# A change to a kernel

A Trainium2 kernel in raw Bass. Each change is traced through the code before it is run; then its result is given, and at the end why.

## The inputs

From the reference program:

~~~python
kernel_name = 'mk_gnn_resnorm_d1_gnn_r64_c692fb'
_drawn_inputs = setup_inputs
def setup_inputs(seed: int=0):
    np.random.seed(seed)
    _w = jnp.asarray
    def _rec_inputs():
        import jax
        import jax.numpy as jnp
        _gk = jax.random.key(seed)
        x = -0.000202 + 1 * jax.random.normal(jax.random.fold_in(_gk, 1), (50000, 64), jnp.float32)
        src = jax.random.randint(jax.random.fold_in(_gk, 2), (25000,), 0, 50000, jnp.int32)
        dst = jnp.minimum((50000 * jax.random.uniform(jax.random.fold_in(_gk, 3), (25000,)) ** 2.0).astype(jnp.int32), 49999)
        _o = jnp.argsort(dst, stable=True)
        src = src[_o]
        dst = dst[_o]
        edge_attr_64 = -6.74381e-05 + 0.999835 * jax.random.normal(jax.random.fold_in(_gk, 12), (25000, 64), jnp.float32)
        edge_type_10 = jax.random.randint(jax.random.fold_in(_gk, 13), (25000,), 0, 10, jnp.int32)
        return (x, src, dst, edge_attr_64, edge_type_10)
    x, src, dst, edge_attr_64, edge_type_10 = _rec_inputs()
    def _L0_gnn_setup():
        import jax, jax.numpy as jnp
        import numpy as np
        NEG_SLOPE = 0.01
        N_NODES = 100000
        N_EDGES = 1250000
        N_REL = 10
        D = 64
        key = jax.random.key(seed)
        ks = jax.random.split(key, 8)
        return {'nfeat': jax.random.normal(ks[0], (N_NODES, D), dtype=jnp.float32), 'efeat': jax.random.normal(ks[1], (N_EDGES, D), dtype=jnp.float32), 'relation_weight': jax.random.normal(ks[2], (N_REL, D, D), dtype=jnp.float32) * (1.0 / np.sqrt(D)), 'res_fc_w': jax.random.normal(ks[3], (D, D), dtype=jnp.float32) * (1.0 / np.sqrt(D)), 'res_fc2_w': jax.random.normal(ks[4], (D, D), dtype=jnp.float32) * (1.0 / np.sqrt(D)), 'src': jax.random.randint(ks[5], (N_EDGES,), 0, N_NODES, dtype=jnp.int32), 'dst': jnp.sort(jax.random.randint(ks[6], (N_EDGES,), 0, N_NODES, dtype=jnp.int32)), 'etype': jax.random.randint(ks[7], (N_EDGES,), 0, N_REL, dtype=jnp.int32)}
    _L0_gnn_all = _L0_gnn_setup()
    _L0_gnn_in = {k: v for k, v in _L0_gnn_all.items() if k in ('relation_weight', 'res_fc_w', 'res_fc2_w')}
    del _L0_gnn_all
    return {'x': x, 'src': src, 'dst': dst, 'edge_attr_64': edge_attr_64, 'edge_type_10': edge_type_10, 'L0_gnn_relation_weight': _L0_gnn_in['relation_weight'], 'L0_gnn_res_fc_w': _L0_gnn_in['res_fc_w'], 'L0_gnn_res_fc2_w': _L0_gnn_in['res_fc2_w']}
def setup_inputs(seed=0):
    import zlib
    import numpy as np
    out = dict(_drawn_inputs(seed))
    spreads = {}
    factors = {}
    for name, (base, spread) in spreads.items():
        noise = np.random.default_rng([zlib.crc32(name.encode()), seed]).standard_normal(out[name].shape)
        drawn = base * np.exp(spread * noise) if base else spread * noise
        out[name] = jnp.asarray(drawn.astype(out[name].dtype))
    for name, factor in factors.items():
        out[name] = (out[name] * factor).astype(out[name].dtype)
    return out
~~~

## The kernel

This version passes the check below. Parts that the changes do not touch are left out, as marked.

~~~python
from contextlib import ExitStack
import concourse.bass as bass
from concourse import mybir
ALU = mybir.AluOpType
ACT = mybir.ActivationFunctionType
AX = mybir.AxisListType
F32 = mybir.dt.float32
I32 = mybir.dt.int32
P = 128
DMA = 16
COLS = 8
QUAD = 4
BIG = 3.0e38
NONE = 1.0e30
FAR = 1 << 20
SLOPE = 0.01
EPS = 1e-5
RX = 13
RT = 2
RM = 4
RE = 3
RS = 4
RI = 4
RZ = 6
RO = 3
RW = 12
def wait(eng, sem, value):
    if value > 0:
        eng.wait_ge(sem, value)
def gnn_resnorm(nc, x, src, dst, eattr, etype, relw, resw, resw2, out):
    N, D = x.shape
    E = src.shape[0]
    R = relw.shape[0]
    T = -(-E // P)
    NS = -(-T // COLS)
    DR = 512 // D
    DB = P * DR
    ND = -(-N // DB)
    PL = (N - (ND - 1) * DB) // DR
    PL0 = PL // DMA * DMA
    LASTC = E - (P - 1) * T
    A0 = (P - 1) // DMA * DMA
    assert D == 64 and T % QUAD == 0 and (N - (ND - 1) * DB) % DR == 0 and 0 < LASTC < T and T - LASTC <= E
    def cols(s):
        return min(COLS, T - s * COLS)
    def groups(s):
        return cols(s) // QUAD
    G_BEFORE = [0]
    for s in range(NS):
        G_BEFORE.append(G_BEFORE[-1] + groups(s))
    Q_BEFORE = [2 * n for n in G_BEFORE]
    C_BEFORE = [QUAD * n for n in G_BEFORE]
    def tiles(s):
        return [d for d in range(3 * s + 3, 3 * s + 6) if 0 <= d < ND]
    LAST = NS + 3
    TR_DENSE, TR_PAIR, tr_uses = {}, {}, 0
    for s in range(-1, LAST + 1):
        for d in tiles(s)[0:1]:
            TR_DENSE[d], tr_uses = tr_uses, tr_uses + 1
        if 0 <= s - 2 < NS:
            for g in range(groups(s - 2)):
                TR_PAIR[s - 2, g], tr_uses = tr_uses, tr_uses + 1
        for d in tiles(s)[1:3]:
            TR_DENSE[d], tr_uses = tr_uses, tr_uses + 1
    ROW_BLOCKS = list(range(6, 26, 4))
    CHUNK = 8
    PER_STEP = 4
    def columns(s):
        return [(j, side) for j in range(cols(s)) for side in range(2) if not (s in ROW_BLOCKS and (j, side) == (cols(s) - 1, 1))]
    E_NEED, e_count = [], [0] * RE
    for s in range(NS):
        e_count[s % RE] += (3 if s * COLS < LASTC else 2) * DMA
        E_NEED.append(e_count[s % RE])
    hist = nc.dram_tensor("hist", [P * T, D], F32).ap()
    typ_d = nc.dram_tensor("typ_d", [T, P], F32).ap()
    with ExitStack() as ctx:
        def sb(name, shape, dt=F32):
            return ctx.enter_context(nc.sbuf_tensor(name, shape, dt))
        def ps(name, shape):
            return ctx.enter_context(nc.psum_tensor(name, shape, F32))
        def sem(name):
            return ctx.enter_context(nc.semaphore(name))
        def sems(name, n):
            return [sem(f"{name}{i}") for i in range(n)]
        ident = sb("ident", [P, P])
        before = sb("before", [P, P])
        ones2 = sb("ones2", [P, 2])
        eps_t = sb("eps_t", [P, 1])
        w_rel = sb("w_rel", [P, R, D])
        res_rows = sb("res_rows", [D, 3 * D])
        bd_cat = sb("bd_cat", [P, 2, P])
        bd_both = sb("bd_both", [P, P])
        ends_i = sb("ends_i", [P, 2, T], I32)
        next_i = sb("next_i", [P, 2], I32)
        type_i = sb("type_i", [P, T], I32)
        type_f = sb("type_f", [P, T])
        type_T = sb("type_T", [P, 2, P])
        dst_f0 = sb("dst_f0", [P, T + 1])
        dst_f = sb("dst_f", [P, T + 1])
        same = sb("same", [P, T])
        start = sb("start", [P, T])
        row_i = sb("row_i", [P, T], I32)
        inf_f = sb("inf_f", [P, T + 1])
        sel = sb("sel", [P, T])
        scr = sb("scr", [P, T])
        m_all = sb("m_all", [P, T + 1])
        s_all = sb("s_all", [P, T + 1])
        pbase = sb("pbase", [P, 1])
        fix = sb("fix", [P, 16])
        fix_i = sb("fix_i", [P, 2], I32)
        row_ids = sb("row_ids", [1, len(ROW_BLOCKS), P], I32)
        xsd = sb("xsd", [P, RX, COLS, 2, D])
        typ = sb("typ", [P, RT, COLS * P])
        xm = sb("xm", [P, RM, COLS * P])
        ea = sb("ea", [P, RE, COLS, D])
        es = sb("es", [P, RS, COLS, D])
        g_t = sb("g_t", [P, 512])
        prod = sb("prod", [P, 512])
        wx = sb("wx", [P, COLS, D])
        delta = sb("delta", [P, 2, 2, COLS])
        wd = sb("wd", [P, 2, 2, COLS])
        rs = sb("rs", [P, 2, COLS])
        x_in = sb("x_in", [P, RI, 512])
        dT = sb("dT", [P, 2, 512])
        rd = sb("rd", [P, 2, 512])
        sqd = sb("sqd", [P, 2, 512])
        zd = sb("zd", [P, RZ, 512])
        zsd = sb("zsd", [P, DR])
        o_t = sb("o_t", [P, RO, 512])
        ssq = sb("ssq", [P, 2, 4, COLS])
        sd = sb("sd", [P, 2, 4, COLS])
        rstd = sb("rstd", [P, 2, 4, COLS])
        h_t = sb("h_t", [P, COLS, D])
        uw = sb("uw", [P, COLS, 2, D])
        uwT = sb("uwT", [P, 2, 512])
        l12 = sb("l12", [P, COLS, 2, D])
        zf = sb("zf", [P, COLS, D])
        zs = sb("zs", [P, COLS])
        zcf = sb("zcf", [P, 2, COLS, D])
        sqf = sb("sqf", [P, COLS, D])
        out_r = sb("out_r", [P, RW, COLS, D])
        msk = sb("msk", [P, P])
        off = sb("off", [P, P])
        xfix = sb("xfix", [P, D])
        es_end = sb("es_end", [P, D])
        out_fix = sb("out_fix", [P, D])
        xT_ps = ps("xT_ps", [P, COLS * P])
        t_ps = ps("t_ps", [P, 512])
        h_ps = ps("h_ps", [P, 512])
        tr_ps = ps("tr_ps", [P, 512])
        y_ps = ps("y_ps", [P, 1024])
        s_ps = ps("s_ps", [P, 512])
        YQ = 256
        consts, ident_done, before_done, pbase_done = sem("consts"), sem("ident_done"), sem("before_done"), sem("pbase_done")
        ends_in, type_in, next_in, w_in = sem("ends_in"), sem("type_in"), sem("next_in"), sem("w_in")
        next_set, resT, typeT_done, typeT_out, typ_saved = (
            sem("next_set"), sem("resT"), sem("typeT_done"), sem("typeT_out"), sem("typ_saved"))
        dst_cast, dst_masked, last_done, setup_w, setup_t, setup_d, setup_m = (
            sem("dst_cast"), sem("dst_masked"), sem("last_done"), sem("setup_w"), sem("setup_t"), sem("setup_d"), sem("setup_m"))
        gathered = sems("gathered", RX)
        rows_in, ids_in = sems("rows_in", len(ROW_BLOCKS)), sem("ids_in")
        typ_in = sems("typ_in", RT)
        e_in = sems("e_in", RE)
        x_loaded = sems("x_loaded", RI)
        hist_stored = sems("hist_stored", RS)
        o_stored = sems("o_stored", RO)
        scattered = sems("scattered", RW)
        xT_done, masked, quad_done, eadd_done = sem("xT_done"), sem("masked"), sem("quad_done"), sem("eadd_done")
        tanh_done, prod_done, att_done, max_done = sem("tanh_done"), sem("prod_done"), sem("att_done"), sem("max_done")
        sub_done, delta_done, exp_done, wx_done = sem("sub_done"), sem("delta_done"), sem("exp_done"), sem("wx_done")
        chain_done, den_done, frec_done = sem("chain_done"), sem("den_done"), sem("frec_done")
        tr_in, tr_out, y_done, relu_done = sem("tr_in"), sem("tr_out"), sem("y_done"), sem("relu_done")
        zadd_done, zsum_done, zmid_done, dsq_done, dred_done = (
            sem("zadd_done"), sem("zsum_done"), sem("zmid_done"), sem("dsq_done"), sem("dred_done"))
        sqrt_done, rec_done, dmul_done = sem("sqrt_done"), sem("rec_done"), sem("dmul_done")
        h_done, uw_done, y12_done, pf_done = sem("h_done"), sem("uw_done"), sem("y12_done"), sem("pf_done")
        l_done, z1_done, z2_done, fsum_done, fsub_done = sem("l_done"), sem("z1_done"), sem("z2_done"), sem("fsum_done"), sem("fsub_done")
        fsq_done, red2_done, fmul_done, xfix_done = sem("fsq_done"), sem("red2_done"), sem("fmul_done"), sem("xfix_done")
        fx_pe, fx_v, fx_act, end_in, fix_out = sem("fx_pe"), sem("fx_v"), sem("fx_act"), sem("end_in"), sem("fix_out")
        def turn(n, ring):
            return n // ring + 1
        def x_parts(d):
            if d < ND - 1:
                return [(0, P)]
            return [(0, PL0), (PL0, PL)] if 0 < PL0 < PL else [(0, PL)]
        def x_need(d):
            return (turn(d, RI) + len(x_parts(d)) - 1) * DMA
        def o_need(k):
            mine = [d for d in range(ND) if d % RO == k]
            return sum(len(x_parts(d)) for d in mine) * DMA
        block = ctx.enter_context(nc.Block())
        @block.sync
        def _(sp):
            def table(dram, tile, done):
                rows = dram[0:(P - 1) * T].rearrange("(p c) -> p c", c=T)
                sp.dma_start(tile[0:A0, 0:T], rows[0:A0, :]).then_inc(done, DMA)
                sp.dma_start(tile[A0:P - 1, 0:T], rows[A0:P - 1, :]).then_inc(done, DMA)
                sp.dma_start(tile[P - 1:P, 0:LASTC], dram[(P - 1) * T:E].rearrange("(a c) -> a c", a=1)).then_inc(done, DMA)
                sp.dma_start(tile[P - 1:P, LASTC:T], dram[0:T - LASTC].rearrange("(a c) -> a c", a=1)).then_inc(done, DMA)
            table(src, ends_i[:, 0, :], ends_in)
            table(dst, ends_i[:, 1, :], ends_in)
            def load_x(d):
                if not 0 <= d < ND:
                    return
                if d >= RI:
                    sp.wait_ge(tr_in, TR_DENSE[d - RI] + 1)
                for a, b in x_parts(d):
                    sp.dma_start(x_in[a:b, d % RI, :], x[d * DB + a * DR:d * DB + b * DR, :].rearrange("(p j) f -> p (j f)", j=DR)
                                 ).then_inc(x_loaded[d % RI], DMA)
            def store_o(d):
                sp.wait_ge(dmul_done, d + 1)
                for a, b in x_parts(d):
                    sp.dma_start(out[d * DB + a * DR:d * DB + b * DR, :].rearrange("(p j) f -> p (j f)", j=DR), o_t[a:b, d % RO, :]
                                 ).then_inc(o_stored[d % RO], DMA)
            load_x(0)
            for n, w in enumerate([resw, resw, resw2]):
                sp.dma_start(res_rows[:, n * D:(n + 1) * D], w[:, :]).then_inc(w_in, DMA)
            table(etype, type_i[:, :], type_in)
            for h in range(2):
                sp.dma_start(w_rel[h * D:(h + 1) * D, :, :], relw.rearrange("r i o -> i r o")).then_inc(w_in, DMA)
            heads = dst[T:(P - 1) * T].rearrange("(p c) -> p c", c=T)
            sp.wait_ge(next_set, 1)
            sp.dma_start(next_i[0:P - 2, :], heads[:, 0:2]).then_inc(next_in, DMA)
            sp.dma_start(next_i[P - 2:P - 1, :], dst[(P - 1) * T:(P - 1) * T + 2].rearrange("(a c) -> a c", a=1)).then_inc(next_in, DMA)
            def load_typ(s):
                if not 0 <= s < NS:
                    return
                wait(sp, masked, (s - RT + 1) * R)
                n = cols(s) * P
                sp.dma_start(typ[:, s % RT, 0:n],
                             typ_d.rearrange("c e -> (c e)")[s * COLS * P:s * COLS * P + n].partition_broadcast(P)
                             ).then_inc(typ_in[s % RT], DMA)
            edge_rows = eattr[0:(P - 1) * T, :].rearrange("(p c) f -> p c f", c=T)
            edge_last = eattr[(P - 1) * T:E, :].rearrange("(a c) f -> a c f", a=1)
            def load_e(s):
                if not 0 <= s < NS:
                    return
                wait(sp, eadd_done, s - RE + 1)
                c0, n = s * COLS, cols(s)
                n2 = min(n, LASTC - c0)
                done = e_in[s % RE]
                sp.dma_start(ea[0:A0, s % RE, 0:n, :], edge_rows[0:A0, c0:c0 + n, :]).then_inc(done, DMA)
                sp.dma_start(ea[A0:P - 1, s % RE, 0:n, :], edge_rows[A0:P - 1, c0:c0 + n, :]).then_inc(done, DMA)
                if n2 > 0:
                    sp.dma_start(ea[P - 1:P, s % RE, 0:n2, :], edge_last[:, c0:c0 + n2, :]).then_inc(done, DMA)
            def store_hist(e):
                sp.wait_ge(chain_done, C_BEFORE[e + 1])
                sp.dma_start(hist.rearrange("(p c) f -> p c f", c=T)[:, e * COLS:e * COLS + cols(e), :],
                             es[:, e % RS, 0:cols(e), :]).then_inc(hist_stored[e % RS], DMA)
            ids = [sp.alloc_register(f"id{i}") for i in range(CHUNK)]
            def load_ids(k):
                c = ROW_BLOCKS[k] * COLS + cols(ROW_BLOCKS[k]) - 1
                every = dst[0:(P - 1) * T].rearrange("(p c) -> c p", c=T)
                sp.dma_start(row_ids[0:1, k, 0:P - 1], every[c:c + 1, :], allow_slow_non_contiguous=True).then_inc(ids_in, DMA)
                last = (P - 1) * T + c if c < LASTC else c - LASTC
                sp.dma_start(row_ids[0:1, k, P - 1:P], dst[last:last + 1].rearrange("(a c) -> a c", a=1)).then_inc(ids_in, DMA)
            def rows_at(n):
                k, part = divmod(n, P // CHUNK)
                if not 0 <= n < len(ROW_BLOCKS) * (P // CHUNK):
                    return
                s, j = ROW_BLOCKS[k], cols(ROW_BLOCKS[k]) - 1
                if part == 0:
                    sp.wait_ge(ids_in, 2 * len(ROW_BLOCKS) * DMA)
                    wait(sp, z2_done, s - RX + 1)
                p0 = part * CHUNK
                sp.load(ids, row_ids[0:1, k, p0:p0 + CHUNK])
                for i in range(CHUNK):
                    node = sp.snap(ids[i], min_val=0, max_val=N - 1)
                    sp.dma_start(xsd[p0 + i:p0 + i + 1, s % RX, j, 1, :], x[bass.DynSlice(node, 1), :]).then_inc(rows_in[k], DMA)
            load_x(1)
            load_x(2)
            load_e(0)
            sp.wait_ge(typeT_out, 2)
            sp.dma_start(typ_d[0:P, :], type_T[:, 0, :]).then_inc(typ_saved, DMA)
            sp.dma_start(typ_d[P:T, :], type_T[0:T - P, 1, :]).then_inc(typ_saved, DMA)
            sp.wait_ge(typ_saved, 2 * DMA)
            load_typ(0)
            load_x(3)
            load_e(1)
            for k in range(len(ROW_BLOCKS)):
                load_ids(k)
            for s in range(-1, LAST + 1):
                d = 3 * s + 3
                load_typ(s + 1 if s >= 0 else NS)
                load_e(s + 2 if s >= 0 else NS)
                rows_at((s - 1) * PER_STEP)
                load_x(d + 4)
                load_x(d + 5)
                rows_at((s - 1) * PER_STEP + 1)
                for n in tiles(s - 1)[0:2]:
                    store_o(n)
                rows_at((s - 1) * PER_STEP + 2)
                load_x(d + 6)
                for n in tiles(s - 1)[2:3]:
                    store_o(n)
                rows_at((s - 1) * PER_STEP + 3)
                if 0 <= s - 1 < NS:
                    store_hist(s - 1)
        @block.gpsimd
        def _(pool):
            pool.wait_ge(consts, 2)
            pool.affine_select(ident[:, :], ident[:, :], [[-1, P]], ALU.not_equal, 1.0, base=0,
                               channel_multiplier=1).then_inc(ident_done, 1)
            pool.affine_select(before[:, :], before[:, :], [[-1, P]], ALU.is_ge, 0.0, base=-1,
                               channel_multiplier=1).then_inc(before_done, 1)
            def gather(s):
                wait(pool, z2_done, s - RX + 1)
                for j, side in columns(s):
                    c = s * COLS + j
                    pool.indirect_dma_start(
                        xsd[:, s % RX, j, side, :], None, x[:, :],
                        bass.IndirectOffsetOnAxis(ap=ends_i[:, side, c:c + 1], axis=0),
                    ).then_inc(gathered[s % RX], DMA)
            pool.wait_ge(ends_in, 8 * DMA)
            gather(0)
            pool.iota(pbase[:, :], [[0, 1]], base=-1, channel_multiplier=T,
                      allow_small_or_imprecise_dtypes=True).then_inc(pbase_done, 1)
            pool.wait_ge(dst_cast, 2)
            pool.affine_select(dst_f[:, :], dst_f0[:, :], [[-1, T + 1]], ALU.is_ge, float(FAR),
                               base=E - 1, channel_multiplier=-T).then_inc(dst_masked, 1)
            for s in range(1, NS):
                gather(s)
            for k in range(RO):
                pool.wait_ge(o_stored[k], o_need(k))
            top = pool.to_reg(N - 1)
            def scatter(s):
                pool.wait_ge(fmul_done, s + 1)
                for j in range(cols(s)):
                    c = s * COLS + j
                    pool.indirect_dma_start(
                        out[:, :], bass.IndirectOffsetOnAxis(ap=row_i[:, c:c + 1], axis=0),
                        out_r[:, s % RW, j, :], None, bounds_check=top, oob_is_err=False,
                    ).then_inc(scattered[s % RW], DMA)
            pool.wait_ge(setup_d, 9)
            for s in range(NS - 6):
                scatter(s)
            for k in range(RS):
                pool.wait_ge(hist_stored[k], len(range(k, NS, RS)) * DMA)
            pool.indirect_dma_start(
                es_end[:, :], None, hist[:, :],
                bass.IndirectOffsetOnAxis(ap=fix_i[:, 0:1], axis=0)).then_inc(end_in, DMA)
            for s in range(NS - 6, NS):
                scatter(s)
            pool.wait_ge(fx_act, 6)
            pool.indirect_dma_start(
                out[:, :], bass.IndirectOffsetOnAxis(ap=fix_i[:, 1:2], axis=0),
                out_fix[:, :], None, bounds_check=top, oob_is_err=False).then_inc(fix_out, DMA)
            for k in range(RW):
                pool.wait_ge(scattered[k], sum(cols(s) for s in range(k, NS, RW)) * DMA)
            pool.wait_ge(fix_out, DMA)
        @block.tensor
        def _(pe):
            pe.wait_ge(ident_done, 1)
            pe.wait_ge(w_in, 5 * DMA)
            pe.transpose(s_ps[:, 0:D], res_rows[:, 0:2 * D], ident[0:D, 0:D])
            pe.transpose(s_ps[:, D:2 * D], res_rows[:, D:3 * D], ident[0:D, 0:D]).then_inc(resT, 1)
            pe.wait_ge(setup_t, 1)
            pe.transpose(y_ps[:, 0:P], type_f[:, 0:P], ident[:, :])
            pe.transpose(y_ps[0:T - P, P:2 * P], type_f[:, P:T], ident[:, :]).then_inc(typeT_done, 1)
            pe.wait_ge(dst_cast, 2)
            pe.matmul(y_ps[:, 512:512 + P], dst_f0[:, T - 1:T].to_broadcast([P, P]), ident[:, :],
                      start=True, stop=True).then_inc(last_done, 1)
            pe.wait_ge(setup_w, 7)
            def turn_in(s):
                pe.wait_ge(gathered[s % RX], sum(len(columns(n)) for n in range(s % RX, s + 1, RX)) * DMA)
                if s in ROW_BLOCKS:
                    pe.wait_ge(rows_in[ROW_BLOCKS.index(s)], P * DMA)
                wait(pe, masked, s * R)
                for j in range(cols(s)):
                    mm = pe.transpose(xT_ps[:, j * P:(j + 1) * P], xsd[:, s % RX, j, :, :].rearrange("p a f -> p (a f)"),
                                      ident[:, :])
                mm.then_inc(xT_done, 1)
            def scores(e):
                pe.wait_ge(prod_done, e + 1)
                wait(pe, delta_done, e)
                if e >= 2:
                    pe.wait_ge(pf_done, Q_BEFORE[e - 1])
                half = cols(e) // 2
                b = (e % 2) * COLS
                for i in range(half):
                    mm = pe.matmul(s_ps[:, b:b + 2 * half].rearrange("p (h i) -> p i h", h=2)[:, i, :],
                                   prod[:, i * P:(i + 1) * P], ones2[:, :], start=True, stop=True)
                mm.then_inc(att_done, 1)
            def add_edges(s):
                pe.wait_ge(e_in[s % RE], E_NEED[s])
                wait(pe, tanh_done, s)
                half = cols(s) // 2
                for i in range(half):
                    for h in range(2):
                        mm = pe.matmul(h_ps[h * D:(h + 1) * D, i * P:(i + 1) * P], ea[:, s % RE, h * half + i, :], ident[:, :],
                                       start=(i == 0), stop=False, skip_group_check=True)
                mm.then_inc(eadd_done, 1)
            def quad(s, r):
                pe.wait_ge(masked, s * R + r + 1)
                if r == 0:
                    wait(pe, prod_done, s)
                b = (s * R + r) % RM
                n = cols(s) // 2 * P
                for h in range(2):
                    pe.matmul(t_ps[h * D:(h + 1) * D, 0:n], w_rel[0:D, r, :], xm[0:D, b, h * n:(h + 1) * n],
                              start=(r == 0), stop=(r == R - 1), skip_group_check=True)
                    mm = pe.matmul(h_ps[(1 - h) * D:(2 - h) * D, 0:n], w_rel[D:P, r, :], xm[D:P, b, (1 - h) * n:(2 - h) * n],
                                   start=False, stop=(r == R - 1), skip_group_check=True)
                mm.then_inc(quad_done, 1)
            def dense_turn(d):
                pe.wait_ge(x_loaded[d % RI], x_need(d))
                wait(pe, tr_out, TR_DENSE[d])
                for j in range(4):
                    mm = pe.transpose(tr_ps[:, j * P:(j + 1) * P], x_in[:, d % RI, j * P:(j + 1) * P], ident[:, :])
                mm.then_inc(tr_in, 1)
            def dense_y(d):
                pe.wait_ge(tr_out, TR_DENSE[d] + 1)
                wait(pe, zadd_done, d)
                for j in range(4):
                    mm = pe.matmul(y_ps[:, j * 2 * P:(j + 1) * 2 * P], dT[:, d % 2, j * P:(j + 1) * P],
                                   bd_cat.rearrange("p k f -> p (k f)"), start=True, stop=True)
                mm.then_inc(y_done, 1)
            def pair_turn(f, g):
                pe.wait_ge(uw_done, f + 1)
                wait(pe, tr_out, TR_PAIR[f, g])
                for j in range(QUAD):
                    mm = pe.transpose(tr_ps[:, j * P:(j + 1) * P], uw[:, g * QUAD + j, :, :].rearrange("p k f -> p (k f)"),
                                      ident[:, :])
                mm.then_inc(tr_in, 1)
            def pair_y(f, q):
                pe.wait_ge(tr_out, TR_PAIR[f, q // 2] + 1)
                wait(pe, pf_done, Q_BEFORE[f] + q)
                wait(pe, delta_done, min(f + 2, NS))
                for j in range(2):
                    k = (q % 2) * 2 + j
                    mm = pe.matmul(s_ps[:, YQ + j * P:YQ + (j + 1) * P], uwT[:, q // 2, k * P:(k + 1) * P], bd_both[:, :],
                                   start=True, stop=True)
                mm.then_inc(y12_done, 1)
# ... lines 434 to 508 left out
        def _(act):
            def tanh(e):
                n = cols(e) // 2 * P
                act.wait_ge(quad_done, (e + 1) * R)
                wait(act, prod_done, e)
                act.activation(g_t[:, 0:n], h_ps[:, 0:n], ACT.Tanh).then_inc(tanh_done, 1)
            def dense_copy(d):
                act.wait_ge(tr_in, TR_DENSE[d] + 1)
                wait(act, zadd_done, d - 1)
                act.copy(dT[:, d % 2, :], tr_ps[:, :]).then_inc(tr_out, 1)
            def dense_relu(d):
                act.wait_ge(y_done, d + 1)
                wait(act, zadd_done, d - 1)
                act.activation(rd[:, d % 2, :].rearrange("p (j f) -> p j f", j=4),
                               y_ps.rearrange("p (j k f) -> p j k f", j=4, k=2)[:, :, 0, :], ACT.Relu,
                               scale=1.0 - SLOPE).then_inc(relu_done, 1)
            def dense_square(d):
                act.wait_ge(zmid_done, d + 1)
                wait(act, dred_done, d - 1)
                act.activation(sqd[:, d % 2, :], zd[:, d % RZ, :], ACT.Square).then_inc(dsq_done, 1)
            def dense_norm(d):
                s = d // 3
                act.wait_ge(rec_done, s + 1)
                wait(act, o_stored[d % RO], d // RO * DMA)
                for j in range(DR):
                    ins = act.activation(o_t[:, d % RO, j * D:(j + 1) * D], zd[:, d % RZ, j * D:(j + 1) * D], ACT.Copy,
                                         scale=rstd[:, s % 2, d % 3, j:j + 1])
                ins.then_inc(dmul_done, 1)
            def weights(e):
                act.wait_ge(delta_done, e + 1)
                wait(act, den_done, e - 1)
                act.activation(wd[:, e % 2, :, 0:cols(e)], delta[:, e % 2, :, 0:cols(e)], ACT.Exp).then_inc(exp_done, 1)
            def weigh(e, g):
                act.wait_ge(exp_done, e + 1)
                wait(act, chain_done, C_BEFORE[e])
                for j in range(g * QUAD, (g + 1) * QUAD):
                    ins = act.activation(wx[:, j, :], xsd[:, e % RX, j, 0, :], ACT.Copy, scale=wd[:, e % 2, 0, j:j + 1])
                ins.then_inc(wx_done, 1)
            def heads(f, g):
                act.wait_ge(frec_done, f + 1)
                wait(act, uw_done, f)
                for j in range(g * QUAD, (g + 1) * QUAD):
                    ins = act.activation(h_t[:, j, :], es[:, f % RS, j, :], ACT.Copy, scale=rs[:, f % 2, j:j + 1])
                ins.then_inc(h_done, 1)
            def pair_copy(f, g):
                act.wait_ge(tr_in, TR_PAIR[f, g] + 1)
                if f > 0:
                    act.wait_ge(y12_done, min(Q_BEFORE[f - 1] + 2 * g + 2, Q_BEFORE[f]))
                act.copy(uwT[:, g, :], tr_ps[:, :]).then_inc(tr_out, 1)
            def pair_out(f, q):
                act.wait_ge(y12_done, Q_BEFORE[f] + q + 1)
                wait(act, z1_done, f)
                act.copy(l12[:, 2 * q:2 * q + 2, :, :],
                         s_ps[:, YQ:YQ + 2 * P].rearrange("p (j k f) -> p j k f", j=2, k=2)).then_inc(pf_done, 1)
            def roots(s):
                wait(act, dred_done, min(ND, 3 * s + 3))
                wait(act, red2_done, min(NS, s - 3))
                wait(act, rec_done, s - 1)
                act.activation(sd[:, s % 2, :, :], ssq[:, s % 2, :, :], ACT.Sqrt, scale=1.0 / D, bias=eps_t[:, 0:1]).then_inc(sqrt_done, 1)
                act.activation(fix[:, 15:16], eps_t[:, 0:1], ACT.Exp)
            def final_square(f):
                act.wait_ge(fsub_done, f + 1)
                wait(act, red2_done, f)
                act.activation(sqf[:, 0:cols(f), :], zcf[:, f % 2, 0:cols(f), :], ACT.Square).then_inc(fsq_done, 1)
            def final_out(f, s):
                act.wait_ge(rec_done, s + 1)
                if f >= RW:
                    act.wait_ge(scattered[f % RW], sum(cols(n) for n in range(f % RW, f, RW)) * DMA)
                for j in range(cols(f)):
                    ins = act.activation(out_r[:, f % RW, j, :], zcf[:, f % 2, j, :], ACT.Copy, scale=rstd[:, s % 2, 3, j:j + 1])
                ins.then_inc(fmul_done, 1)
            act.wait_ge(setup_m, 2)
            for s in range(-1, LAST + 1):
                e, f, l, o = s - 1, s - 2, s - 3, s - 4
                D0, D1, D2 = (n if n in tiles(s) else None for n in (3 * s + 3, 3 * s + 4, 3 * s + 5))
                DP = 3 * s + 2 if 3 * s + 2 in tiles(s - 1) else None
                quarters, done = 2 * groups(f) if 0 <= f < NS else 0, tiles(s - 1)
                if 0 <= e < NS:
                    tanh(e)
                if s == 0:
                    act.wait_ge(xT_done, 1)
                    act.copy(xfix[:, :], xsd[:, 0, 0, 1, :]).then_inc(xfix_done, 1)
                if D0 is not None:
                    dense_copy(D0)
                if 0 <= f < NS:
                    for g in range(groups(f)):
                        heads(f, g)
                if D0 is not None:
                    dense_relu(D0)
                if 0 <= e < NS:
                    weights(e)
                    weigh(e, 0)
                if DP is not None:
                    dense_square(DP)
                if quarters > 0:
                    pair_copy(f, 0)
                if 0 <= e < NS and groups(e) > 1:
                    weigh(e, 1)
                if quarters > 2:
                    pair_copy(f, 1)
                if s >= 0:
                    roots(s)
                if quarters > 0:
                    pair_out(f, 0)
                if D1 is not None:
                    dense_copy(D1)
                for n in done[0:1]:
                    dense_norm(n)
                if quarters > 1:
                    pair_out(f, 1)
                if D0 is not None:
                    dense_square(D0)
                if 0 <= l < NS:
                    final_square(l)
                if D1 is not None:
                    dense_relu(D1)
                if quarters > 2:
                    pair_out(f, 2)
                if D2 is not None:
                    dense_copy(D2)
                for n in done[1:2]:
                    dense_norm(n)
                if quarters > 3:
                    pair_out(f, 3)
                if D1 is not None:
                    dense_square(D1)
                for n in done[2:3]:
                    dense_norm(n)
                if s == NS + 1:
                    act.wait_ge(fx_v, 7)
                    act.activation(before[:, :], off[:, :], ACT.Exp, bias=fix[:, 5:6]).then_inc(fx_act, 1)
                    act.activation(fix[:, 6:7], fix[:, 2:3], ACT.Exp, bias=fix[:, 5:6]).then_inc(fx_act, 1)
                if s == NS + 2:
                    act.wait_ge(fx_pe, 4)
                    act.copy(msk[:, :], xT_ps[:, 512:512 + P]).then_inc(fx_act, 1)
                    act.wait_ge(fx_pe, 5)
                    act.copy(off[:, :], xT_ps[:, 0:P]).then_inc(fx_act, 1)
                if D2 is not None:
                    dense_relu(D2)
                if s == NS + 3:
                    act.wait_ge(fx_v, 21)
                    act.activation(fix[:, 11:12], fix[:, 10:11], ACT.Sqrt, scale=1.0 / D, bias=eps_t[:, 0:1]).then_inc(fx_act, 1)
                    act.wait_ge(fx_v, 22)
                    act.activation(out_fix[:, :], before[:, D:2 * D], ACT.Copy, scale=fix[:, 12:13]).then_inc(fx_act, 1)
                if 0 <= o < NS:
                    final_out(o, s)
        @block.vector
        def _(v):
            v.memset(ident[:, :], 0.0).then_inc(consts, 1)
            v.memset(before[:, :], 1.0).then_inc(consts, 1)
            v.memset(next_i[:, :], FAR).then_inc(next_set, 1)
            v.memset(bd_cat[:, 0, :], 0.0).then_inc(setup_w, 1)
            v.memset(bd_both[:, :], 0.0).then_inc(setup_w, 1)
            v.memset(ones2[:, :], 0.0).then_inc(setup_m, 1)
            v.memset(ssq[:, :, :, :], 1.0)
            v.memset(eps_t[:, :], EPS)
            v.memset(es[:, RS - 1, COLS - 1, :], 0.0)
            v.memset(m_all[:, 0:1], 0.0)
            v.memset(s_all[:, 0:1], 0.0)
            v.memset(start[:, 0:1], -BIG)
            v.memset(inf_f[:, T:T + 1], 0.0)
            v.wait_ge(setup_m, 1)
            v.memset(ones2[0:D, 0:1], 1.0)
            v.memset(ones2[D:P, 1:2], 1.0).then_inc(setup_m, 1)
            v.wait_ge(type_in, 4 * DMA)
            v.tensor_copy(type_f[:, :], type_i[:, :]).then_inc(setup_t, 1)
            v.wait_ge(resT, 1)
            v.wait_ge(setup_w, 2)
            for h in range(2):
                q = slice(h * D, (h + 1) * D)
                v.tensor_copy(bd_cat[q, 0, q], s_ps[q, 0:D]).then_inc(setup_w, 1)
                v.tensor_copy(bd_both[q, q], s_ps[q, D:2 * D]).then_inc(setup_w, 1)
            v.wait_ge(setup_w, 6)
            v.scalar_tensor_tensor(bd_cat[:, 1, :], bd_cat[:, 0, :], SLOPE, ident[:, :], ALU.mult, ALU.add).then_inc(setup_w, 1)
            v.wait_ge(typeT_done, 1)
            v.tensor_copy(type_T[:, 0, :], y_ps[:, 0:P]).then_inc(typeT_out, 1)
            v.tensor_copy(type_T[0:T - P, 1, :], y_ps[0:T - P, P:2 * P]).then_inc(typeT_out, 1)
            v.wait_ge(ends_in, 8 * DMA)
            v.wait_ge(next_in, 2 * DMA)
            v.tensor_copy(dst_f0[:, 0:T], ends_i[:, 1, :]).then_inc(dst_cast, 1)
            v.tensor_copy(dst_f0[:, T:T + 1], next_i[:, 0:1]).then_inc(dst_cast, 1)
            def masks_of_ends():
                v.wait_ge(last_done, 1)
                v.wait_ge(before_done, 1)
                v.wait_ge(dst_cast, 2)
                v.scalar_tensor_tensor(msk[:, :], y_ps[:, 512:512 + P], dst_f0[:, 0:1], before[:, :], ALU.is_equal, ALU.mult).then_inc(setup_m, 1)
                v.wait_ge(setup_m, 3)
                v.tensor_scalar(off[:, :], msk[:, :], -1.0, NONE, ALU.add, ALU.mult).then_inc(setup_m, 1)
            def tables():
                v.wait_ge(dst_masked, 1)
                v.tensor_tensor(same[:, :], dst_f[:, 0:T], dst_f[:, 1:T + 1], ALU.is_equal).then_inc(setup_d, 1)
                v.tensor_scalar(inf_f[:, 0:T], dst_f[:, 0:T], dst_f[:, 0:1], None, ALU.is_equal).then_inc(setup_d, 1)
                v.wait_ge(setup_d, 2)
                v.tensor_scalar(start[:, 1:T], same[:, 0:T - 1], -1.0, BIG, ALU.add, ALU.mult).then_inc(setup_d, 1)
# ... lines 703 to 719 left out
            def mask(s, r):
                n = cols(s) * P
                if r == 0:
                    v.wait_ge(xT_done, s + 1)
                    v.wait_ge(typ_in[s % RT], turn(s, RT) * DMA)
                wait(v, quad_done, s * R + r + 1 - RM)
                v.scalar_tensor_tensor(xm[:, (s * R + r) % RM, 0:n], typ[:, s % RT, 0:n], float(r), xT_ps[:, 0:n],
                                       ALU.is_equal, ALU.mult).then_inc(masked, 1)
            def product(e):
                n = cols(e) // 2 * P
                v.wait_ge(tanh_done, e + 1)
                wait(v, att_done, e)
                v.tensor_tensor(prod[:, 0:n], t_ps[:, 0:n], g_t[:, 0:n], ALU.mult).then_inc(prod_done, 1)
            def score_max(e):
                c, n = e * COLS, cols(e)
                b = (e % 2) * COLS
                v.wait_ge(att_done, e + 1)
                if e == 0:
                    v.wait_ge(setup_d, 3)
                wait(v, max_done, e)
                v.tensor_tensor_scan(m_all[:, c + 1:c + 1 + n], start[:, c:c + n], s_ps[:, b:b + n],
                                     m_all[:, c:c + 1], ALU.add, ALU.max).then_inc(max_done, 1)
            def differences(e):
                c, n = e * COLS, cols(e)
                b = (e % 2) * COLS
                v.wait_ge(max_done, e + 1)
                wait(v, exp_done, e - 1)
                v.tensor_tensor(delta[:, e % 2, 1, 0:n], m_all[:, c:c + n], m_all[:, c + 1:c + 1 + n], ALU.subtract).then_inc(sub_done, 1)
                v.tensor_tensor(delta[:, e % 2, 0, 0:n], s_ps[:, b:b + n], m_all[:, c + 1:c + 1 + n], ALU.subtract)
            def restarts(e):
                c, n = e * COLS, cols(e)
                v.wait_ge(sub_done, e + 1)
                v.tensor_tensor(delta[:, e % 2, 1, 0:n], delta[:, e % 2, 1, 0:n], start[:, c:c + n], ALU.add).then_inc(delta_done, 1)
            def sum_one(e, j):
                if j >= cols(e):
                    return
                c = e * COLS + j
                v.wait_ge(wx_done, G_BEFORE[e] + j // QUAD + 1)
                wait(v, chain_done, c)
                if j == 0 and e >= RS:
                    v.wait_ge(h_done, G_BEFORE[e - RS + 1])
                    v.wait_ge(hist_stored[e % RS], e // RS * DMA)
                old = es[:, e % RS, j - 1, :] if j else es[:, (e - 1) % RS, COLS - 1, :]
                v.scalar_tensor_tensor(es[:, e % RS, j, :], old, wd[:, e % 2, 1, j:j + 1], wx[:, j, :],
                                       ALU.mult, ALU.add).then_inc(chain_done, 1)
            def sums(e):
                c, n = e * COLS, cols(e)
                v.wait_ge(exp_done, e + 1)
                wait(v, den_done, e)
                v.tensor_tensor_scan(s_all[:, c + 1:c + 1 + n], wd[:, e % 2, 1, 0:n], wd[:, e % 2, 0, 0:n],
                                     s_all[:, c:c + 1], ALU.mult, ALU.add).then_inc(den_done, 1)
            def inverse(e):
                c, n = e * COLS, cols(e)
                v.wait_ge(den_done, e + 1)
                if e >= 2:
                    v.wait_ge(h_done, G_BEFORE[e - 1])
                v.reciprocal(rs[:, e % 2, 0:n], s_all[:, c + 1:c + 1 + n]).then_inc(frec_done, 1)
            def dense_add(d):
                v.wait_ge(relu_done, d + 1)
                wait(v, dmul_done, d - RZ + 1)
                v.tensor_tensor(zd[:, d % RZ, :].rearrange("p (j f) -> p j f", j=4), rd[:, d % 2, :].rearrange("p (j f) -> p j f", j=4),
                                y_ps.rearrange("p (j k f) -> p j k f", j=4, k=2)[:, :, 1, :], ALU.add).then_inc(zadd_done, 1)
            def dense_total(d):
                v.wait_ge(zadd_done, d + 1)
                v.tensor_reduce(zsd[:, :], zd[:, d % RZ, :].rearrange("p (j f) -> p j f", f=D), AX.X, ALU.add).then_inc(zsum_done, 1)
            def dense_centre(d):
                v.wait_ge(zsum_done, d + 1)
                z = zd[:, d % RZ, :].rearrange("p (j f) -> p j f", f=D)
                v.scalar_tensor_tensor(z, zsd[:, :].unsqueeze(2).to_broadcast([P, DR, D]), -1.0 / D, z, ALU.mult, ALU.add).then_inc(zmid_done, 1)
            def dense_sum(d):
                v.wait_ge(dsq_done, d + 1)
                wait(v, sqrt_done, d // 3 - 1)
                v.tensor_reduce(ssq[:, d // 3 % 2, d % 3, :], sqd[:, d % 2, :].rearrange("p (j f) -> p j f", f=D), AX.X,
                                ALU.add).then_inc(dred_done, 1)
            def inverse_roots(s):
                v.wait_ge(sqrt_done, s + 1)
                wait(v, fmul_done, s - 5)
                wait(v, dmul_done, min(ND, 3 * (s - 1)))
                v.reciprocal(rstd[:, s % 2, :, :], sd[:, s % 2, :, :]).then_inc(rec_done, 1)
            def pair(f):
                n = cols(f)
                xd = xsd[:, f % RX, 0:n, 1, :]
                v.wait_ge(h_done, G_BEFORE[f + 1])
                if f > 0:
                    v.wait_ge(tr_in, TR_PAIR[f - 1, groups(f - 1) - 1] + 1)
                v.tensor_tensor(uw[:, 0:n, 0, :], h_t[:, 0:n, :], xd, ALU.add)
                v.tensor_tensor(uw[:, 0:n, 1, :], h_t[:, 0:n, :], xd, ALU.mult).then_inc(uw_done, 1)
            def leaky(f):
                n = cols(f)
                v.wait_ge(pf_done, Q_BEFORE[f + 1])
                l = l12[:, 0:n, :, :].rearrange("p j k f -> p (j k f)")
                v.scalar_tensor_tensor(l, l, SLOPE, l, ALU.mult, ALU.max).then_inc(l_done, 1)
            def final_add(f):
                n = cols(f)
                v.wait_ge(l_done, f + 1)
                v.tensor_tensor(zf[:, 0:n, :], l12[:, 0:n, 0, :], l12[:, 0:n, 1, :], ALU.add).then_inc(z1_done, 1)
            def final_add_x(f):
                n = cols(f)
                v.wait_ge(z1_done, f + 1)
                v.tensor_tensor(zf[:, 0:n, :], zf[:, 0:n, :], xsd[:, f % RX, 0:n, 1, :], ALU.add).then_inc(z2_done, 1)
            def final_sum(f):
                n = cols(f)
                v.wait_ge(z2_done, f + 1)
                v.tensor_reduce(zs[:, 0:n], zf[:, 0:n, :], AX.X, ALU.add).then_inc(fsum_done, 1)
            def final_centre(f):
                n = cols(f)
                v.wait_ge(fsum_done, f + 1)
                wait(v, fmul_done, f - 1)
                v.scalar_tensor_tensor(zcf[:, f % 2, 0:n, :], zs[:, 0:n].unsqueeze(2).to_broadcast([P, n, D]), -1.0 / D,
                                       zf[:, 0:n, :], ALU.mult, ALU.add).then_inc(fsub_done, 1)
            def final_squares(f):
                n = cols(f)
                v.wait_ge(fsq_done, f + 1)
                wait(v, sqrt_done, f + 3)
                v.tensor_reduce(ssq[:, f % 2, 3, 0:n], sqf[:, 0:n, :], AX.X, ALU.add).then_inc(red2_done, 1)
            masks_of_ends()
            for s in range(-1, LAST + 1):
                main, e, f, l = 0 <= s < NS, s - 1, s - 2, s - 3
                D0, D1, D2 = (n if n in tiles(s) else None for n in (3 * s + 3, 3 * s + 4, 3 * s + 5))
                DP = 3 * s + 2 if 3 * s + 2 in tiles(s - 1) else None
# ... lines 840 to 980 left out
def kernel(**inputs):
# ... lines 982 to 986 left out
    for name in ["x", "src", "dst", "edge_attr_64", "edge_type_10", "L0_gnn_relation_weight", "L0_gnn_res_fc_w",
# ... lines 988 to 990 left out
        args.append(nc.dram_tensor(f"in_{name}", a.shape, mybir.dt.from_np(a.dtype), kind="ExternalInput").ap())
    args.append(nc.dram_tensor("out", inputs["x"].shape, F32, kind="ExternalOutput").ap())
    gnn_resnorm(nc, *args)
    return run_bass_kernel_spmd(nc, [arrays], core_ids=[0]).results[0]["out"]
~~~

## The check

Each version is built for the chip and then run in the instruction-level simulator with its race detector on. The run must end, and the outputs must be finite and agree with the reference within bounds. A version can fail by a data race, a semaphore race, a deadlock, NaN or inf, wrong values, a read of memory that it has not written, or a refusal by the build. The simulator fills memory that was never written with NaN and refuses most reads of bytes that still belong to an earlier tile. The race detector takes semaphore waits and drains, with what follows from them, as order. Queue order serves between TensorE's matmuls and transposes, except in the row-tile case below; on another engine it does not order a compute instruction's write after an earlier compute instruction's read, whatever the distance. It also counts as data races, when nothing orders them, two engines on one PSUM bank and 32-partition quadrant, reads included; two matmuls from different row tiles of one tiling mode into one bank and quadrant; and two Pool instructions in which different Q7 cores both read or both write the same 16 partitions, the cores being counted from each operand's start partition. A wait on an engine's compute instruction covers its earlier compute instructions. Most reads of SBUF or PSUM bytes last written under another tensor's name are refused, padding included.

## Change 1, to the kernel above

~~~diff
--- before.py
+++ after.py
@@ -65,8 +65,11 @@
     ROW_BLOCKS = list(range(6, 26, 4))
     CHUNK = 8
     PER_STEP = 4
+    ACT_BLOCKS = [12, 21]
+    ACT_CHUNK = 4
     def columns(s):
-        return [(j, side) for j in range(cols(s)) for side in range(2) if not (s in ROW_BLOCKS and (j, side) == (cols(s) - 1, 1))]
+        return [(j, side) for j in range(cols(s)) for side in range(2) if not (s in ROW_BLOCKS and (j, side) == (cols(s) - 1, 1))
+                and not (s in ACT_BLOCKS and (j, side) == (cols(s) - 1, 1))]
     E_NEED, e_count = [], [0] * RE
     for s in range(NS):
         e_count[s % RE] += (3 if s * COLS < LASTC else 2) * DMA
@@ -108,7 +111,7 @@
         pbase = sb("pbase", [P, 1])
         fix = sb("fix", [P, 16])
         fix_i = sb("fix_i", [P, 2], I32)
-        row_ids = sb("row_ids", [1, len(ROW_BLOCKS), P], I32)
+        row_ids = sb("row_ids", [1, len(ROW_BLOCKS + ACT_BLOCKS), P], I32)
         xsd = sb("xsd", [P, RX, COLS, 2, D])
         typ = sb("typ", [P, RT, COLS * P])
         xm = sb("xm", [P, RM, COLS * P])
@@ -158,7 +161,7 @@
         dst_cast, dst_masked, last_done, setup_w, setup_t, setup_d, setup_m = (
             sem("dst_cast"), sem("dst_masked"), sem("last_done"), sem("setup_w"), sem("setup_t"), sem("setup_d"), sem("setup_m"))
         gathered = sems("gathered", RX)
-        rows_in, ids_in = sems("rows_in", len(ROW_BLOCKS)), sem("ids_in")
+        rows_in, ids_in = sems("rows_in", len(ROW_BLOCKS + ACT_BLOCKS)), sem("ids_in")
         typ_in = sems("typ_in", RT)
         e_in = sems("e_in", RE)
         x_loaded = sems("x_loaded", RI)
@@ -249,7 +252,8 @@
                              es[:, e % RS, 0:cols(e), :]).then_inc(hist_stored[e % RS], DMA)
             ids = [sp.alloc_register(f"id{i}") for i in range(CHUNK)]
             def load_ids(k):
-                c = ROW_BLOCKS[k] * COLS + cols(ROW_BLOCKS[k]) - 1
+                s = (ROW_BLOCKS + ACT_BLOCKS)[k]
+                c = s * COLS + cols(s) - 1
                 every = dst[0:(P - 1) * T].rearrange("(p c) -> c p", c=T)
                 sp.dma_start(row_ids[0:1, k, 0:P - 1], every[c:c + 1, :], allow_slow_non_contiguous=True).then_inc(ids_in, DMA)
                 last = (P - 1) * T + c if c < LASTC else c - LASTC
@@ -260,7 +264,7 @@
                     return
                 s, j = ROW_BLOCKS[k], cols(ROW_BLOCKS[k]) - 1
                 if part == 0:
-                    sp.wait_ge(ids_in, 2 * len(ROW_BLOCKS) * DMA)
+                    sp.wait_ge(ids_in, 2 * len(ROW_BLOCKS + ACT_BLOCKS) * DMA)
                     wait(sp, z2_done, s - RX + 1)
                 p0 = part * CHUNK
                 sp.load(ids, row_ids[0:1, k, p0:p0 + CHUNK])
@@ -277,7 +281,7 @@
             load_typ(0)
             load_x(3)
             load_e(1)
-            for k in range(len(ROW_BLOCKS)):
+            for k in range(len(ROW_BLOCKS + ACT_BLOCKS)):
                 load_ids(k)
             for s in range(-1, LAST + 1):
                 d = 3 * s + 3
@@ -363,8 +367,8 @@
             pe.wait_ge(setup_w, 7)
             def turn_in(s):
                 pe.wait_ge(gathered[s % RX], sum(len(columns(n)) for n in range(s % RX, s + 1, RX)) * DMA)
-                if s in ROW_BLOCKS:
-                    pe.wait_ge(rows_in[ROW_BLOCKS.index(s)], P * DMA)
+                if s in ROW_BLOCKS + ACT_BLOCKS:
+                    pe.wait_ge(rows_in[(ROW_BLOCKS + ACT_BLOCKS).index(s)], P * DMA)
                 wait(pe, masked, s * R)
                 for j in range(cols(s)):
                     mm = pe.transpose(xT_ps[:, j * P:(j + 1) * P], xsd[:, s % RX, j, :, :].rearrange("p a f -> p (a f)"),
@@ -577,6 +581,20 @@
                 for j in range(cols(f)):
                     ins = act.activation(out_r[:, f % RW, j, :], zcf[:, f % 2, j, :], ACT.Copy, scale=rstd[:, s % 2, 3, j:j + 1])
                 ins.then_inc(fmul_done, 1)
+            act_ids = [act.alloc_register(f"aid{i}") for i in range(ACT_CHUNK)]
+            def rows_act(n):
+                k, part = divmod(n, P // ACT_CHUNK)
+                if not 0 <= n < len(ACT_BLOCKS) * (P // ACT_CHUNK):
+                    return
+                s, j = ACT_BLOCKS[k], cols(ACT_BLOCKS[k]) - 1
+                if part == 0:
+                    act.wait_ge(ids_in, 2 * len(ROW_BLOCKS + ACT_BLOCKS) * DMA)
+                    wait(act, z2_done, s - RX + 1)
+                p0 = part * ACT_CHUNK
+                act.load(act_ids, row_ids[0:1, len(ROW_BLOCKS) + k, p0:p0 + ACT_CHUNK])
+                for i in range(ACT_CHUNK):
+                    node = act.snap(act_ids[i], min_val=0, max_val=N - 1)
+                    act.dma_start(xsd[p0 + i:p0 + i + 1, s % RX, j, 1, :], x[bass.DynSlice(node, 1), :]).then_inc(rows_in[len(ROW_BLOCKS) + k], DMA)
             act.wait_ge(setup_m, 2)
             for s in range(-1, LAST + 1):
                 e, f, l, o = s - 1, s - 2, s - 3, s - 4
@@ -593,6 +611,8 @@
                 if 0 <= f < NS:
                     for g in range(groups(f)):
                         heads(f, g)
+                rows_act(3 * (s - 1))
+                rows_act(3 * (s - 1) + 1)
                 if D0 is not None:
                     dense_relu(D0)
                 if 0 <= e < NS:
@@ -632,6 +652,7 @@
                     pair_out(f, 3)
                 if D1 is not None:
                     dense_square(D1)
+                rows_act(3 * (s - 1) + 2)
                 for n in done[2:3]:
                     dense_norm(n)
                 if s == NS + 1:
~~~

### Trace

1. The diff, in order.
   - `ACT_BLOCKS = [12, 21]`, `ACT_CHUNK = 4`: new constants. `columns(s)` drops (last column, side 1) for blocks 12 and 21.
   - `row_ids` grows from 5 to 7 rows of 128 int32. `rows_in` grows from 5 to 7 semaphores.
   - `load_ids(k)` takes its step from the joined list and runs for seven k.
   - `rows_at` waits for `ids_in` over seven blocks.
   - `turn_in` waits on `rows_in` for the new blocks too.
   - ScalarE gets `act_ids`, `rows_act(n)` and three calls per step: two after `heads`, one after `dense_square(D1)`. They write `xsd[.., s % RX, j, 1, :]`.

2. Sizes. N = 50000, E = 25000, T = ceil(25000/128) = 196, and NS = 25, with 4 columns in the last step. LASTC = 25000 - 127*196 = 108. Blocks 12 and 21 both have 8 columns, so j = 7 and c = 103 or 175.

3. Does the space still fit? `row_ids` grows from 2560 to 3584 bytes per partition. Adding every `sb` tensor in bytes: everything before `xsd` comes to 21584. `xsd` (53248) brings 74832, `typ` and `xm` 99408, `ea` and `es` 113744, and `g_t` through `rs` 120208. `x_in` through `sqd` brings 140688, `zd`, `zsd` and `o_t` 159152, and the `ssq` group 159920. `h_t` through `sqf` brings 182480, `out_r` 207056, and the rest 208848. The Trainium skill gives about 208 KiB usable. The margin is about 4,000 bytes, so it fits. Two more semaphores fit in the 256 on the core, of which some are reserved.

4. Do the counts for gathered columns agree? For s = 12, `columns(12)` has 15 entries, so Pool adds 15*16 = 240 to `gathered[12]`, and `turn_in(12)` waits for the sum of the same function. Slot 8 holds blocks 8 and 21: 16 + 15 = 31 DMAs, 496 in both places. The counts match.

5. Are the ids written before they are read? `load_ids` issues two DMAs for each of seven k, so `ids_in` reaches 14*16 = 224, and both waits are `2 * 7 * DMA` = 224. For k = 5, c = 103 < 108 and the last id is `dst[24892 + 103]`. For k = 6, c = 175 and the last id is `dst[67]`, the same wrap as in `table`. Partitions 0..126 come from row c of `every`. The values are node ids within 0..49999, inside the snap bounds. All SP waits ahead of `load_ids` concern setup, none of them ScalarE's step 1, so `ids_in` can fill.

6. Is the new `xsd` write legal and exclusive? One row of 256 bytes goes to one partition by a DMA issued from ScalarE. The Trainium skill names ACT as an HWDGE issuer beside SP. Pool no longer writes that (column, side) for these blocks, and 128 DMAs give `rows_in[5 + k]` the 2048 that `turn_in` wants. The bytes each have one writer.

7. Are the previous readers of the slot done? Block 12 uses slot 12 for the first time, and its wait value is 12 - 13 + 1 = 0. Block 21 uses slot 8 after block 8, and part 0 waits for `z2_done` >= 9. `final_add_x(8)` raises it to 9, and that instruction comes after the transposes and `pair(8)`, through the chain that produced `l12`. Column 7 side 1 of block 8 has no later reader in the printed code. The write-after-read is ordered.

8. Can that `z2_done` wait block ScalarE? Part 0 of block 21 is n = 32. With 3*(s-1) + 2 = 32, this is the third call of step 11. Earlier in the same step `final_square(8)` waited for `fsub_done` >= 9, and `final_centre(8)` runs after `fsum_done` 9, hence after `z2_done` 9. The value is already there, so that wait costs nothing.

9. When does each block's last part go out? There are 128/4 = 32 parts per block, n = 0..63 in all.
   - Block 12: s = 1 issues n = 0, 1, 2; s = 2 issues 3, 4, 5; s = 11 issues 30, 31 and then 32. Its last part, n = 31, goes out in step 11. The first ScalarE instruction that needs block 12 is `tanh(12)`, in step 13. This block is early enough.
   - Block 21: n = 32 in step 11; s = 12 issues 33, 34, 35; s = 16 issues 45, 46, 47; s = 21 issues 60, 61, 62; s = 22 issues 63. The last part, n = 63, is accepted because 63 < 64. It carries partitions 124..127.

10. Is n = 63 issued before anything on ScalarE needs block 21? In step 22, e = 21, and the loop body begins:
   `if 0 <= e < NS: tanh(e)`,
   with `act.wait_ge(quad_done, (e + 1) * R)`, that is 22*10 = 220. The calls `rows_act(3 * (s - 1))` stand after `dense_copy` and `heads` of the same step.
   - `quad_done` 220 needs `quad(21, 9)`, which waits `masked` >= 21*10 + 10 = 220.
   - `mask(21, 0)` has `v.wait_ge(xT_done, s + 1)`, which is 22.
   - `xT_done` 22 comes from the last transpose of `turn_in(21)`, which waits `rows_in[6]` >= 2048.
   - By the end of step 21, ScalarE has issued n = 32..62, which is 31 parts of 4 rows: 124 DMAs, 1984. The four missing DMAs lie behind `tanh(21)` in ScalarE's own stream.

11. Could any other queue supply those four rows? `rows_at` on SP indexes only `ROW_BLOCKS` and increments `rows_in[0..4]`. Pool's `columns(21)` leaves the column out. `rows_in[6]` has no other source. Each engine runs one instruction stream, so ScalarE cannot reach n = 63 while `tanh(21)` waits. The order of the left-out PE and VectorE loops does not matter, since the cycle uses only waits inside the printed functions. ScalarE waits on PE, PE on VectorE's masks, VectorE on PE's transpose, and that transpose on ScalarE.

12. Weighing. Space, id loads, slot reuse and counts hold up. The schedule for block 21 starts one part late in step 11 (n = 32 as the third call) and so ends one part late, in step 22, behind the wait that depends on it. This happens on every schedule, and no earlier race or refusal appears in the printed lines. The forecast is that the run stops with `rows_in[6]` at 1984 of 2048.

Verdict before the run: it deadlocks (chance of passing: 3 in 100).

### Result

The version deadlocked.

~~~text
DeadlockException: Deadlock detected!
simulate(): machine quiescent with 5 timeline(s) still parked — deadlock:
  Core 0: DVE waits for PE, PE waits for ACT, ACT waits for DVE.
  Core 0: DVE is stuck at I-16488 (EventSemaphore, just before kernel.py:747): xT_done (Sem169) is 21 and must be >= 22. PE I-9312 (Matmult, kernel.py:374) would add 1, but comes 8 instructions after I-9304, where PE is stuck; 3 more instructions would add to it.
  Core 0: PE is stuck at I-9304 (EventSemaphore, just before kernel.py:374): rows_in6 (Sem139) is 1920 and must be >= 2048. ACT I-13821 (DMACopy, kernel.py:597) would add 16, but comes 33 instructions after I-13774, where ACT is stuck; 7 more instructions would add to it.
  Core 0: ACT is stuck at I-13774 (EventSemaphore, just before kernel.py:544): delta_done (Sem178) is 20 and must be >= 21. DVE I-16504 (TensorTensor, kernel.py:773) would add 1, but comes 10 instructions after I-16488, where DVE is stuck; 4 more instructions would add to it.
  Core 0: SP is stuck at I-5020 (DMACopy, kernel.py:251): chain_done (Sem181) is 160 and must be >= 168. DVE I-16517 (TensorScalarPtr, kernel.py:784) would add 1, but comes 18 instructions after I-16488, where DVE is stuck; 35 more instructions would add to it.
  Core 0: PL is stuck at I-6376 (DMACopy, kernel.py:334): fmul_done (Sem207) is 17 and must be >= 18. ACT I-13852 (Activation, kernel.py:582) would add 1, but comes 48 instructions after I-13774, where ACT is stuck; 7 more instructions would add to it.
~~~

## Trying a fix

Steps 10 and 11 see `rows_act(63)` late, but the ring closes one step sooner. PE's line has `rows_in6` at 1920 of 2048: 120 rows, n = 32..61. ACT has made the first two calls of step 21 and stands in `weights(20)`, wanting `delta_done` 21. DVE reaches that `restarts(20)` only after `mask(21, 0)`, which wants `xT_done` 22, and PE's `turn_in(21)` wants the rows of n = 62 and 63, behind `weights(20)`. The line at fault is `divmod(n, P // ACT_CHUNK)` with one chunk per call. Block 21 starts in step 11, so three chunks per step give only 30 in time. A repair needs a higher rate without an earlier start; two chunks per accepted call supply both.

~~~diff
--- before.py
+++ after.py
@@ -585,5 +585,5 @@
             def rows_act(n):
                 k, part = divmod(n, P // ACT_CHUNK)
-                if not 0 <= n < len(ACT_BLOCKS) * (P // ACT_CHUNK):
+                if not 0 <= k < len(ACT_BLOCKS) or part >= P // (2 * ACT_CHUNK):
                     return
                 s, j = ACT_BLOCKS[k], cols(ACT_BLOCKS[k]) - 1
@@ -591,9 +591,9 @@
                     act.wait_ge(ids_in, 2 * len(ROW_BLOCKS + ACT_BLOCKS) * DMA)
                     wait(act, z2_done, s - RX + 1)
-                p0 = part * ACT_CHUNK
-                act.load(act_ids, row_ids[0:1, len(ROW_BLOCKS) + k, p0:p0 + ACT_CHUNK])
-                for i in range(ACT_CHUNK):
-                    node = act.snap(act_ids[i], min_val=0, max_val=N - 1)
-                    act.dma_start(xsd[p0 + i:p0 + i + 1, s % RX, j, 1, :], x[bass.DynSlice(node, 1), :]).then_inc(rows_in[len(ROW_BLOCKS) + k], DMA)
+                for p0 in range(2 * part * ACT_CHUNK, 2 * (part + 1) * ACT_CHUNK, ACT_CHUNK):
+                    act.load(act_ids, row_ids[0:1, len(ROW_BLOCKS) + k, p0:p0 + ACT_CHUNK])
+                    for i in range(ACT_CHUNK):
+                        node = act.snap(act_ids[i], min_val=0, max_val=N - 1)
+                        act.dma_start(xsd[p0 + i:p0 + i + 1, s % RX, j, 1, :], x[bass.DynSlice(node, 1), :]).then_inc(rows_in[len(ROW_BLOCKS) + k], DMA)
             act.wait_ge(setup_m, 2)
             for s in range(-1, LAST + 1):
~~~

Block 12 now uses n = 0..15, steps 1 to 6, and block 21 n = 32..47, steps 11 to 16, well before `weights(20)`. The first part of block 21 keeps its place and its `z2_done` wait. Each block still has 16 calls of 8 rows, 128 DMAs, 2048 in its semaphore; buffers and registers are unchanged. What remains is a second fault in steps 22 onward, which the stopped run never reached; the printed waits show none. Chance of passing: 90 in 100.

The patched version passed the check.

The run confirms that `rows_in6` fills in time and that block 22 and the end of the loop hide no second fault; the patched version was not run on a chip. The patch cures the fault. It gives up the even spread: n = 16..31 issue nothing. "The line at fault is `divmod(n, P // ACT_CHUNK)`" is false: the patch keeps it. "Still has 16 calls of 8 rows" is false: there were 32 of 4. "So three chunks per step give only 30 in time" does not follow from a start in step 11: it counts from that step's third call, and from its first call 32 would go out before `weights(20)`. Whether `z2_done` 9 can arrive by that first call rests on the left-out VectorE order, so "A repair needs a higher rate" is not shown.

## Why change 1 failed

The rule comes from the code and the message: an engine cannot pass its own wait, so every row DMA that another engine waits for has to stand ahead of the first wait that depends on it. Before the change Pool gathered all of block 21, and ScalarE's stream held none of its rows. A chip would hang on the same semaphores.

The trace in hindsight. The forecast was right; steps 9 and 10 found the real cause, parts of block 21 stuck behind a ScalarE wait that depends on them. The place and count were late.
- Step 10's "31 parts of 4 rows: 124 DMAs, 1984" and step 12's "1984 of 2048" are false: ScalarE stops in step 21 after 30 parts, at 1920, with 8 DMAs missing. Step 12's "ends one part late" is false for the same reason: two parts, n = 62 and 63, stand behind `weights(20)`.
- Step 11's "does not matter" is false for the stop: the left-out VectorE order puts block 21's mask before the `delta_done` increment. The `tanh(21)` cycle is sound, but is not reached.
- Step 9's "The first ScalarE instruction that needs block 12 is `tanh(12)`, in step 13" is false if the left-out VectorE order is the same in step 12, as is likely: `weights(11)` then already waits behind block 12's mask. Step 11 is still early enough.
- Step 3's running totals, from "21584" to "208848", are each 4 short: 21588 to 208852.

The run of the patched version settles the id loads in the simulator.

To carry over. When a change spreads DMAs over an engine's loop and another engine waits for all of them, find the step of the last part and every wait ahead of it on that engine, including waits for an earlier block that the other engines serve only after the new one.
